# A change to a kernel

A Trainium2 kernel in raw Bass. Each change is traced through the code before it is run; then its result is given, and at the end why.

## The inputs

From the reference program:

~~~python
kernel_name = 'mk_sandwich_d2_jaxref_r8_311a29'
~~~

The reference program's inputs, by name, type and shape:

~~~text
L0_attn_x: float32 [1, 1024, 512]
L0_attn_Wq: float32 [512, 512]
L0_attn_Wkv: float32 [512, 256]
L0_attn_Wo: float32 [512, 512]
L0_attn_bo: float32 [512]
L0_ffn_gate_t: int32 [1792, 512]
L0_ffn_up_t: int32 [1792, 512]
L0_ffn_down_t: int32 [512, 1792]
L0_ffn_gate_s: float32 [1792]
L0_ffn_up_s: float32 [1792]
L0_ffn_down_s: float32 [512]
L1_ffn_gate_w: float32 [1376, 512]
L1_ffn_up_w: float32 [1376, 512]
L1_ffn_down_w: float32 [512, 1376]
L1_ffn_gate_a: float32 [16, 512]
L1_ffn_gate_b: float32 [1376, 16]
L1_ffn_up_a: float32 [16, 512]
L1_ffn_up_b: float32 [1376, 16]
L1_ffn_down_a: float32 [16, 1376]
L1_ffn_down_b: float32 [512, 16]
~~~

## The kernel

This version passes the check below. Parts that the changes do not touch are left out, as marked.

~~~python
from contextlib import ExitStack
import concourse.bass as bass
from concourse import mybir
P = 128
T, D = 1024, 512
NT, ND = T // P, D // P
H, G, HD = 32, 8, 16
REP = H // G
TERMS = ((0, 0), (0, 1), (1, 0), (1, 1), (0, 2), (2, 0))
QROWS = HD * len(TERMS)
MROWS = 3
RING = 3
LEAD = 6
UNITS = REP * (NT // 2) * 3
NEG = -1.0e30
LN_EPS = 1.0e-5
FF0, FF1, RANK = 1792, 1376, 16
N0, N1 = FF0 // P, -(-FF1 // P)
TAIL = FF1 - (N1 - 1) * P
FF1P = N1 * P
LAGS = D // 2 + 1
TOPK = 6
SENT = -3.0e38
# ... lines 24 to 31 stand in the diff
def row_tile(pos):
    return NT - 1 - (pos - LEAD) % NT
def unit(pos, h, c):
    before = sum(REP * len(chunks(row_tile(i))) for i in range(pos))
    return before + len(chunks(row_tile(pos))) * h + c
def chunks(qt):
    if qt < NT // 2:
        return [(0, (qt + 1) * P, True)]
    return [(0, D, False), (D, (qt + 1) * P, True)]
EARLY_UNITS = REP * len(chunks(row_tile(0)))
AHEAD_UNITS = UNITS + unit(LEAD, 0, 0)
class Chain:
    def __init__(self, engine, sem, base=0):
        self.engine, self.sem, self.n = engine, sem, base
    def later(self, instruction):
        self.n = self.n + 1
        instruction.then_inc(self.sem, 1)
    def settle(self):
        self.engine.wait_ge(self.sem, self.n)
    def __call__(self, instruction):
        self.later(instruction)
        self.settle()
def build(nc, x_in, Wq, Wkv, Wo, bo, gate_t, up_t, down_t, gate_s, up_s, down_s,
          gate_w, up_w, down_w, gate_a, gate_b, up_a, up_b, down_a, down_b, dft, power, inverse, out):
    with ExitStack() as ctx:
        def sb(name, shape, dt=F32):
            return ctx.enter_context(nc.sbuf_tensor(name, shape, dt))
        def sem(name):
            return ctx.enter_context(nc.semaphore(name))
# ... lines 61 to 63 left out
        arena = sb("arena", [P, int(ARENA * 256)])
        def room(kib, shape, dt=F32):
            n = 1
            for k in shape:
                n *= k
            words = -(-n * (4 if dt in (F32, I32) else 2) // 4)
            start = int(kib * 256)
            assert start + words <= ARENA * 256
            v = arena[:, start:start + words]
            v = v if dt == F32 else v.bitcast(dt)
            names = "abcd"[:len(shape)]
            if len(shape) > 1:
                v = v.rearrange("p (" + " ".join(names) + ") -> p " + " ".join(names),
                                **{names[i]: shape[i] for i in range(len(shape))})
            return v
# ... lines 79 to 81 left out
        w0g = room(37, [ND, FF0], F16)
        w0u = room(51, [ND, FF0], F16)
# ... lines 84 to 87 left out
        ctxt = room(152, [ND, T])
        wo = room(168, [ND, D])
        osb = room(176, [T])
        recb = room(180, [T])
        ctxn = room(184, [T])
        vall = room(188, [NT, G, HD])
        junk = room(192, [REP, D], BF16)
        vcur = room(196, [NT, 32])
        strip = room(197, [D], BF16)
        wq = room(80, [ND, D])
        wkv = room(88, [ND, 2 * G * HD])
        wk = room(92, [ND, P])
        xnt = room(96, [ND, T])
        xn = room(152, [NT, D])
        prep_p = [room(at, [2, D]) for at in (28, 32, 128, 132)]
# ... lines 103 to 114 stand in the diff
        w1g = room(80, [2, ND, FF1], F16)
        w1u = room(101.5, [2, ND, FF1], F16)
        xt = room(123, [NCH, 2, ND, CH], F16)
        y = room(139, [SUB, D])
        u_sb = room(143, [2, CH])
        sg = room(145, [2, CH])
        hs = room(147, [2, CH])
        hid = room(149, [2, 2, CH], F16)
        top = room(151, [SUB, 8])
        wspec = room(152, [ND, CH])
        wback = room(152, [SUB, D])
        sqp = room(156, [2, 2, ND, CH], F16)
        wt = room(164, [2, ND, CH], F16)
        sq = room(168, [2, 2, CH])
        corr = room(172, [SUB, D + 2])
        expc = room(176.25, [SUB, D])
        nat = room(180.25, [2, SUB, 2, D], F16)
# ... lines 132 to 140 left out
        mv = sb("mv", [P, NT, 2])
        var = sb("var", [P, NT])
        rstd = sb("rstd", [P, NT])
        nw = sb("nw", [P, 3, NT])
# ... lines 145 to 151 left out
        ps = ctx.enter_context(nc.psum_tensor("ps", [P, 8, 512], F32))
        def s_bank(g, u):
            if isinstance(g, int) and EARLY_UNITS <= UNITS * g + u < AHEAD_UNITS:
                return ps[:, (UNITS * g + u) % 4, :]
            return ps[:, u % 2, :]
        st_bank = lambda n: ps[:, 2 + 2 * (n % 2):4 + 2 * (n % 2), :]
        o_bank = ps[:, 6:8, :]
# ... lines 159 to 169 left out
        pieces_stored = [sem("pieces_stored0"), sem("pieces_stored1")]
        kt_loaded, qt_loaded, ones_ready = sem("kt_loaded"), sem("qt_loaded"), sem("ones_ready")
        s_ready, s_taken = sem("s_ready"), sem("s_taken")
        m3_ready, mt_ready, mt_stored, m_loaded = sem("m3_ready"), sem("mt_ready"), sem("mt_stored"), sem("m_loaded")
        st_ready, p_ready, masked, pv_done, vcur_ready = sem("st_ready"), sem("p_ready"), sem("masked"), sem("pv_done"), sem("vcur_ready")
        o_taken, den_stored, den_loaded = sem("o_taken"), sem("den_stored"), sem("den_loaded")
        rec_ready, rec_stored, rec_loaded = sem("rec_ready"), sem("rec_stored"), sem("rec_loaded")
        ctx_ready, ctx_stored, ctx_stored_last = sem("ctx_ready"), sem("ctx_stored"), sem("ctx_stored_last")
        out_done = sem("out_done")
        def rsqrt(link, n):
            v, r = var[:, 0:n], rstd[:, 0:n]
            link(nc.vector.tensor_scalar(r.bitcast(I32), v.bitcast(I32), -0.5, float(0x5F3759DF), ALU.mult, ALU.add))
            for _ in range(3):
                link(nc.vector.tensor_tensor(nw[:, 0, 0:n], r, r, ALU.mult))
                link(nc.vector.scalar_tensor_tensor(out=nw[:, 1, 0:n], in0=nw[:, 0, 0:n], scalar=-0.5, in1=v,
# ... lines 185 to 202 stand in the diff
        y_ready, y_free = sem("y_ready"), sem("y_free")
        tr_done = [sem(f"tr_done{j}") for j in range(4 * NCH)]
        nat_ready = sem("nat_ready")
        rows_loaded, late_row_loaded = sem("rows_loaded"), sem("late_row_loaded")
        scales0_loaded, scales0_ready = sem("scales0_loaded"), sem("scales0_ready")
        w0_cast = [sem(f"w0_cast{i}") for i in range(3)]
        w0_loaded = [sem(f"w0_loaded{i}") for i in range(3)]
        lora_added = sem("lora_added")
        lora_clear, lora_split, lora_stacked = sem("lora_clear"), sem("lora_split"), sem("lora_stacked")
        lora_w_loaded = [sem(f"lora_w_loaded{i}") for i in range(4)]
        lora_in, lora_ready, lora_taken = sem("lora_in"), sem("lora_ready"), sem("lora_taken")
        lora_stored = [sem(f"lora_stored{i}") for i in range(4)]
        prep_loaded = [sem(f"prep_loaded{b}") for b in range(4)]
        prep_done = sem("prep_done")
        prep_stored = [sem(f"prep_stored{b}") for b in range(4)]
        exps_ready, pw_stored, pw_loaded = sem("exps_ready"), sem("pw_stored"), sem("pw_loaded")
        prep_chain = sem("prep_chain")
# ... lines 220 to 226 stand in the diff
        f_ready, f_taken, sq_ready, sqh_ready, sqp_ready, c_ready = (
            sem("f_ready"), sem("f_taken"), sem("sq_ready"), sem("sqh_ready"), sem("sqp_ready"), sem("c_ready"))
        top_ready, e_ready = sem("top_ready"), sem("e_ready")
        corr_taken, b_ready, unfolded = sem("corr_taken"), sem("b_ready"), sem("unfolded")
        wf_ready, wf_taken, prod_ready, prodh_ready, prodp_ready = (
            sem("wf_ready"), sem("wf_taken"), sem("prod_ready"), sem("prodh_ready"), sem("prodp_ready"))
        f1_ready = sem("f1_ready")
        x_done, pick_done = sem("x_done"), sem("pick_done")
        w16_d = [dram("w0g_d", [FF0, D], F16), dram("w0u_d", [FF0, D], F16), dram("w0d_d", [D, FF0], BF16)]
        lora_d = dram("lora_d", [2, FF1, D])
        lorad_d = dram("lorad_d", [D, FF1])
        w1n_d = dram("w1n_d", [4, FF1, D], F16)
        w1dn_d = dram("w1dn_d", [2, D, FF1P], F16)
        pw_d = dram("pw_d", [FF1P])
        drow_d = dram("drow_d", [D])
# ... lines 242 to 253 left out
        rsum = sb("rsum", [P, 8])
        notdc = sb("notdc", [P, 1])
        NB = 2 * N1 + ND
        A_AT = (0, D, 2 * D)
        NA = 2 * D + FF1
        lora_a = room(112, [NA])
        lora_ares = room(122, [NA])
        lora_ap = room(37, [3, NA], BF16)
        lora_at = room(51.5, [NA], BF16)
        lora_bs = room(56.5, [NB, P], BF16)
        lora_bt = room(63, [NB, P], BF16)
        lora_b = room(69.5, [NB, RANK])
        lora_bres = room(71.25, [NB, RANK])
        lora_out = room(176, [4, D])
        lora_w = room(152, [4, D])
# ... lines 269 to 280 stand in the diff
            return 1, (n - FIRST1) // N1, (n - FIRST1) % N1
        def rows_of(n):
            layer, _, ht = place(n)
            return TAIL if layer and ht == N1 - 1 else P
        def is_last(n):
            layer, _, ht = place(n)
            return ht == (N0, N1)[layer] - 1
        def order_of(n):
            layer, c, _ = place(n)
            return NCH * layer + c
        def y_bank(k, i):
            return (6, 4)[k % 2] + i
        def height(m, n):
            return TAIL if m < 2 and n == N1 - 1 else P
        def sp_early(sp):
            sp.dma_start(sc0[:, 0, :], gate_s.rearrange("(n p) -> p n", p=P), allow_slow_non_contiguous=True).then_inc(scales0_loaded, 16)
            sp.dma_start(sc0[:, 1, :], up_s.rearrange("(n p) -> p n", p=P), allow_slow_non_contiguous=True).then_inc(scales0_loaded, 16)
            sp.dma_start(row_b[:, :], bo.rearrange("(a d) -> a d", a=1).broadcast_to([P, D])).then_inc(rows_loaded, 16)
# ... lines 299 to 305 stand in the diff
                sp.dma_start(lora_b[:, m * N1:(m + 1) * N1 - 1, :], b[0:full, :].rearrange("(n p) r -> p n r", p=P)).then_inc(lora_in, 16)
                sp.dma_start(lora_b[0:TAIL, (m + 1) * N1 - 1, :], b[full:FF1, :]).then_inc(lora_in, 16)
            sp.dma_start(lora_b[:, 2 * N1:NB, :], down_b.rearrange("(n p) r -> p n r", p=P)).then_inc(lora_in, 16)
            for at, a in zip(A_AT, (gate_a, up_a, down_a)):
                sp.dma_start(lora_a[0:RANK, at:at + a.shape[1]], a).then_inc(lora_in, 16)
        def sp_lora_stack(sp):
            sp.wait_ge(lora_split, 1)
            sp.dma_start_transpose(lora_bt[:, :, :], lora_bs.rearrange("p n c -> p (n c)")).then_inc(lora_stacked, 16)
            for t, (_, piece) in enumerate(TERMS):
                sp.dma_start(lora_at[RANK * t:RANK * (t + 1), :], lora_ap[0:RANK, piece, :]).then_inc(lora_stacked, 16)
        def lora_tile(w, m, n, j):
            if m < 2:
                return w[m][n * P:n * P + height(m, n), :]
            return w[2][n * P:(n + 1) * P, j * (FF1 // 4):(j + 1) * (FF1 // 4)]
        def sp_weights0(sp, i):
# ... lines 321 to 329 left out
        def hidden_store(sp, ht, then_load=None):
# ... lines 331 to 335 left out
        def down_load(sp, o):
            sp.dma_start(prep_dp, lorad_d[o * P:(o + 1) * P, :]).then_inc(pd_loaded, 16)
# ... lines 338 to 355 left out
        def w1d_transposes(sp, n0, n1, loaded):
            for piece in range(2):
                sp.dma_start_transpose(w1d[:, piece, n0:n1, :], w1dn_d[piece, :, n0 * P:n1 * P]).then_inc(w1_loaded[loaded], 16)
        def sp_rest(sp):
            transposes(sp, "attn", 0)
            sp.wait_ge(o_ready, SUB * NCH)
            sp.dma_start(row_late, bo.rearrange("(a d) -> a d", a=1).broadcast_to([P, D])).then_inc(late_row_loaded, 16)
            transposes(sp, "attn", 1)
            transposes(sp, "attn", 2)
            sp.wait_ge(o_free, SUB * 3)
            sp.dma_start(row_b[:, :], down_s.rearrange("(a d) -> a d", a=1).broadcast_to([P, D])).then_inc(rows_loaded, 16)
            hidden_store(sp, 8, 10)
            hidden_store(sp, 9)
            hidden_store(sp, 10)
            sp.wait_ge(exps_ready, 1)
            sp.dma_start(pw_d.rearrange("(n p) -> p n", p=P), pw1[:, :], allow_slow_non_contiguous=True).then_inc(pw_stored, 16)
# ... lines 372 to 377 stand in the diff
            transposes(sp, "ffn", 0)
            w1_transpose(sp, w1g[:, 1], 1, 0)
            transposes(sp, "attn", 3)
            down_store(sp, 0)
            w1_transpose(sp, w1u[:, 0], 2, 1)
            down_store(sp, 1)
            transposes(sp, "lags", 0)
            transposes(sp, "ffn", 1)
            down_store(sp, 2)
            down_store(sp, 3)
            sp.wait_ge(f1_ready, 1)
            sp.dma_start(drow_d.rearrange("(n p) -> p n", p=P), f1[:, :], allow_slow_non_contiguous=True).then_inc(drow_stored, 16)
            sp.wait_ge(pd_stored, 16 * ND)
            w1_transpose(sp, w1u[:, 1], 3, 1)
# ... lines 392 to 403 left out
            transposes(sp, "rolled", 2)
            transposes(sp, "lags", 3)
            out_store(sp, 0)
            transposes(sp, "rolled", 3)
            for c in range(1, NCH):
                out_store(sp, c)
            sp.wait_ge(out_done, 16 * NCH)
        W1D_CUT = 5
        def out_store(sp, c):
            sp.wait_ge(x_done, c + 1)
            sp.dma_start(out[0].rearrange("(t p) d -> p t d", p=P)[:, SUB * c:SUB * (c + 1), :],
                         x[:, SUB * c:SUB * (c + 1), :]).then_inc(out_done, 16)
        def moments(link):
            link.settle()
# ... lines 418 to 425 stand in the diff
                                                   ALU.subtract, ALU.mult))
            link.settle()
        def shifted(link, c, to, first=False):
            was = shift[:, SUB * c:SUB * (c + 1)]
            link(nc.vector.scalar_tensor_tensor(out=was if first else moved[:, :], in0=mv[:, 0:SUB, 0], scalar=-1.0, in1=rstd[:, 0:SUB],
                                                op0=ALU.mult, op1=ALU.mult))
            if not first:
                link(nc.vector.tensor_tensor(to, was, moved[:, :], ALU.add))
        def row_stats(link, of):
            for i in range(SUB):
                link.later(nc.vector.bn_stats(stats[:, i, :], of[:, i, :]))
        def added(link, c, first=False):
            for i in range(SUB):
                xi = x[:, SUB * c + i, :]
                link.later(nc.vector.scalar_tensor_tensor(out=xi, in0=y[:, i, :], scalar=rstd[:, i:i + 1], in1=xi,
                                                          op0=ALU.mult, op1=ALU.add))
# ... lines 442 to 444 left out
            link(nc.vector.tensor_scalar(rstd[:, 0:SUB], rstd[:, 0:SUB], XS, None, ALU.mult))
        def normalised_rows(link, c):
            normalised(link, x[:, SUB * c:SUB * (c + 1), :])
        def after_attention(dve, link, c):
            for i in range(SUB):
# ... lines 450 to 452 left out
                nc.vector.tensor_tensor(y[:, i, :], ps[:, OUT_BANK[c] + i, :], bias, ALU.add).then_inc(o_free, 1)
                dve.wait_ge(o_free, n + 1)
                link.later(nc.vector.bn_stats(stats[:, i, :], y[:, i, :]))
# ... lines 456 to 459 left out
        def scaled_rows(dve, link, k):
            for i in range(SUB):
                n = SUB * k + i
                dve.wait_ge(y_ready, n + 1)
                nc.vector.tensor_tensor(y[:, i, :], ps[:, y_bank(k, i), :], row_b[:, :], ALU.mult).then_inc(y_free, 1)
                dve.wait_ge(y_free, n + 1)
                link.later(nc.vector.bn_stats(stats[:, i, :], y[:, i, :]))
# ... lines 467 to 481 left out
            moments(link)
            added(link, c)
            normalised_rows(link, c)
            pieces(dve, link, use_of("rolled", c))
        def last_norm(dve, link, c):
            dve.wait_ge(drow_loaded, 16)
            scaled_rows(dve, link, NCH + c)
            moments(link)
            shifted(link, c, moved[:, :])
            for i in range(SUB):
                link.later(nc.vector.tensor_scalar(y[:, i, :], y[:, i, :], rstd[:, i:i + 1], moved[:, i:i + 1], ALU.mult, ALU.add))
            link.settle()
            xc = x[:, SUB * c:SUB * (c + 1), :]
            nc.vector.tensor_tensor(xc, xc, y, ALU.add).then_inc(x_done, 1)
# ... lines 496 to 515 stand in the diff
            dve.wait_ge(unfolded, c + 1)
        def pieces(dve, link, use):
            if use > 1:
                dve.wait_ge(tr_done[use - 2], 16 * SUB)
            for i in range(SUB):
                link.later(nc.vector.tensor_copy(nat[:, use % 2, i, 0, :], y[:, i, :]))
            link.settle()
            for i in range(SUB):
                nc.vector.tensor_tensor(nat[:, use % 2, i, 1, :], y[:, i, :], nat[:, use % 2, i, 0, :], ALU.subtract).then_inc(nat_ready, 1)
            dve.wait_ge(nat_ready, SUB * (use + 1))
        def exponent(link, to, of, least):
            link(nc.vector.tensor_scalar(to.bitcast(I32), of.bitcast(I32), EXPONENT, None, ALU.bitwise_and))
            link(nc.vector.tensor_scalar(to, to, least, None, ALU.max))
        def inverse_of(link, to, of, shift):
            link(nc.vector.tensor_scalar(to.bitcast(I32), of.bitcast(I32), -1.0, float((254 + shift) << 23), ALU.mult, ALU.add))
        def lora_pieces(dve, link):
# ... lines 532 to 536 left out
            link.later(nc.vector.tensor_copy(p[:, :, slots[0][0], :], b))
            link(nc.vector.tensor_copy(ap[0], a))
            link.later(nc.vector.tensor_tensor(r, b, p[:, :, slots[0][0], :], ALU.subtract))
            link(nc.vector.tensor_tensor(ar, a, ap[0], ALU.subtract))
            link.later(nc.vector.tensor_copy(p[:, :, slots[1][0], :], r))
            link(nc.vector.tensor_copy(ap[1], ar))
            link.later(nc.vector.tensor_tensor(p[:, :, slots[2][0], :], r, p[:, :, slots[1][0], :], ALU.subtract))
            for piece in range(2):
                for t in slots[piece][1:]:
                    link.later(nc.vector.tensor_copy(p[:, :, t, :], p[:, :, slots[piece][0], :]))
            link.settle()
            nc.vector.tensor_tensor(ap[2], ar, ap[1], ALU.subtract).then_inc(lora_split, 1)
# ... lines 549 to 563 left out
        def hidden_tiles(dve, tiles):
            for ht in tiles:
# ... lines 566 to 576 left out
                for m in range(2):
                    chain.later(nc.vector.tensor_scalar(q[0:h, 2 * m, :], p[:, m, :], ie1[0:h, m, :], None, ALU.mult))
                chain.settle()
                for m in range(2):
                    nc.vector.scalar_tensor_tensor(out=q[0:h, 2 * m + 1, :], in0=p[:, m, :], scalar=ie1[0:h, m, :],
                                                   in1=q[0:h, 2 * m, :], op0=ALU.mult, op1=ALU.subtract).then_inc(prep_done, 1)
# ... lines 583 to 590 left out
        def prepare_down(dve, link, o):
            v, e, ie, high, low = prep_dp, f1[:, o:o + 1], ie1[:, 0, :], prep_dn[:, 0, 0:FF1], prep_dn[:, 1, 0:FF1]
            if o == 0:
                link(nc.vector.memset(prep_dn[:, :, FF1:FF1P], 0.0))
# ... lines 595 to 602 left out
            link(nc.vector.tensor_scalar(high, v, ie, None, ALU.mult))
            nc.vector.scalar_tensor_tensor(out=low, in0=v, scalar=ie, in1=high, op0=ALU.mult, op1=ALU.subtract).then_inc(pd_done, 1)
# ... lines 605 to 607 left out
        def peaks(dve, link, c):
            if c == 0:
                link(nc.vector.memset(corr[:, :, D:D + 2], SENT))
            for i in range(SUB):
                k = SUB * c + i
                dve.wait_ge(c_ready, k + 1)
                cr, p = corr[:, i, :], ps[:, 2 + i, :]
                link.later(nc.vector.tensor_scalar(cr[:, 0:LAGS], p[:, 0:LAGS], 2.0 ** -14, None, ALU.mult))
                nc.vector.tensor_scalar(cr[:, LAGS:D], p[:, D - LAGS:0:-1], 2.0 ** -14, None, ALU.mult).then_inc(corr_taken, 1)
                link.settle()
# ... lines 618 to 635 left out
        def spectra(dve, link, c):
            dve.wait_ge(wf_taken, 2 * (c + 1))
            dve.wait_ge(sqp_ready, 2 * (c + 1))
            half = ND // 2
            t = y.rearrange("p i (a n) -> p (i a) n", a=2)
            for j in range(half):
                a, b = spec[c % 2][:, j, :], spec[c % 2][:, half + j, :]
                al, be = wspec[:, j, :], wspec[:, half + j, :]
                link.later(nc.vector.tensor_tensor(t[:, 0, :], a, al, ALU.mult))
                link.later(nc.vector.tensor_tensor(t[:, 1, :], b, be, ALU.mult))
                link.later(nc.vector.tensor_tensor(t[:, 2, :], a, be, ALU.mult))
                link.later(nc.vector.tensor_tensor(t[:, 3, :], b, al, ALU.mult))
                link.settle()
                if j == 0:
                    link.later(nc.vector.scalar_tensor_tensor(out=a, in0=t[:, 1, :], scalar=notdc[:, 0:1], in1=t[:, 0, :],
                                                              op0=ALU.mult, op1=ALU.add))
                    link(nc.vector.tensor_tensor(b, t[:, 2, :], t[:, 3, :], ALU.subtract))
                    nc.vector.tensor_copy(b[0:1, :], t[0:1, 1, :]).then_inc(prod_ready, 1)
                else:
                    link.later(nc.vector.tensor_tensor(a, t[:, 0, :], t[:, 1, :], ALU.add))
                    nc.vector.tensor_tensor(b, t[:, 2, :], t[:, 3, :], ALU.subtract).then_inc(prod_ready, 1)
                    link.settle()
                dve.wait_ge(prod_ready, half * c + j + 1)
# ... lines 659 to 708 left out
        def lora_take(act, k):
            m, n, _ = lora_jobs[k]
            h, w = (height(m, n), D) if m < 2 else (P, FF1 // 4)
# ... lines 712 to 714 left out
            nc.scalar.copy(lora_out[0:h, k % 4, 0:w], ps[0:h, lora_bank(k), 0:w]).then_inc(lora_taken, 1)
# ... lines 716 to 727 left out
        def act_rest(act):
            act.wait_ge(scales0_ready, 1)
            for n in range(TILES):
                for c in range(NCH):
                    if n == ROWS_AT[c]:
                        spectrum_take(act, c)
                    if n == LAGS_AT[c]:
                        lag_terms(act, c)
                    if n == SPEC_AT[c]:
                        weight_spectrum_take(act, c)
                    if n == PROD_AT[c]:
                        product_high(act, c)
                    if n == BACK_AT[c]:
# ... lines 741 to 745 left out
        def act_tile(act, n):
            layer, _, ht = place(n)
# ... lines 748 to 752 left out
            nc.scalar.activation(sg[0:h, b, :], ps[0:h, b, 0:CH], ACT.Silu, scale=gate[0:h, ht:ht + 1]).then_inc(sg_ready, 1)
            nc.scalar.activation(u_sb[0:h, b, :], ps[0:h, b, CH:2 * CH], ACT.Copy, scale=up[0:h, ht:ht + 1]).then_inc(gu_free, 1)
# ... lines 755 to 760 left out
        def halves(bank):
            return ps[:, bank, :].rearrange("p (f n) -> p f n", f=2)
        def spectrum_take(act, c):
            if c >= 2:
                act.wait_ge(prodp_ready, 2 * (c - 1))
            for j in range(2):
# ... lines 767 to 773 left out
                nc.scalar.copy(sqp[:, c % 2, 0, 2 * j:2 * j + 2, :], sq[:, j]).then_inc(sqh_ready, 1)
# ... lines 775 to 791 left out
        def product_high(act, c):
            act.wait_ge(c_ready, SUB * (c + 1))
            for j in range(2):
                act.wait_ge(prod_ready, 2 * c + j + 1)
                nc.scalar.copy(sqp[:, c % 2, 0, j:ND:2, :], spec[c % 2][:, j:ND:2, :]).then_inc(prodh_ready, 1)
        def back_take(act, c):
            act.wait_ge(sums_ready, c + 1)
            for i in range(SUB):
                k = SUB * c + i
                act.wait_ge(b_ready, k + 1)
                nc.scalar.activation(wback[:, i, :], ps[:, 2 + i, :], ACT.Copy, scale=rsum[:, k:k + 1]).then_inc(back_taken, 1)
        def pool_lora(pool):
            for k, (m, n, j) in enumerate(lora_jobs):
                h, w = (height(m, n), D) if m < 2 else (P, FF1 // 4)
                pool.wait_ge(lora_taken, k + 1)
                pool.wait_ge(lora_w_loaded[k % 4], 16 * (k // 4 + 1))
                nc.gpsimd.tensor_tensor(lora_out[0:h, k % 4, 0:w], lora_out[0:h, k % 4, 0:w], lora_w[0:h, k % 4, 0:w],
                                        ALU.add).then_inc(lora_added, 1)
        def pool_rest(pool):
            for n in range(TILES):
                for c in range(NCH):
                    if n == ROWS_AT[c]:
                        power_low(pool, c)
                    if n == PROD_AT[c]:
# ... lines 816 to 820 left out
        def power_low(pool, c):
            for j in range(2):
                pool.wait_ge(sqh_ready, 2 * c + j + 1)
                nc.gpsimd.tensor_tensor(sqp[:, c % 2, 1, 2 * j:2 * j + 2, :], sq[:, j], sqp[:, c % 2, 0, 2 * j:2 * j + 2, :],
                                        ALU.subtract).then_inc(sqp_ready, 1)
        def product_low(pool, c):
            for j in range(2):
                pool.wait_ge(prodh_ready, 2 * c + j + 1)
                nc.gpsimd.tensor_tensor(sqp[:, c % 2, 1, j:ND:2, :], spec[c % 2][:, j:ND:2, :], sqp[:, c % 2, 0, j:ND:2, :],
                                        ALU.subtract).then_inc(prodp_ready, 1)
# ... lines 831 to 838 left out
        def pool_low(pool, n):
            h, b = rows_of(n), n % 2
            pool.wait_ge(hi_ready, n + 1)
            nc.gpsimd.tensor_tensor(hid[0:h, 1, b, :], hs[0:h, b, :], hid[0:h, 0, b, :], ALU.subtract).then_inc(hid_ready, 1)
        TWO = ((0, 0), (0, 1))
        THREE = ((0, 0), (0, 1), (1, 0))
        def lora_job(pe, k, m, n, j):
# ... lines 846 to 850 left out
            h, w = (height(m, n), D) if m < 2 else (P, FF1 // 4)
            nc.tensor.matmul(ps[0:h, lora_bank(k), 0:w], lora_bt[0:QROWS, m * N1 + n, 0:h],
                             lora_at[0:QROWS, A_AT[m] + j * w:A_AT[m] + (j + 1) * w], start=True, stop=True).then_inc(lora_ready, 1)
        OUT_BANK = (4, 6, 4, 2)
        def pe_rest(pe):
# ... lines 856 to 858 left out
            def out_rows(c, i, chunks_of_ctx):
                for kt in chunks_of_ctx:
                    last = nc.tensor.matmul(ps[:, OUT_BANK[c] + i, :], ctxt[:, kt, (SUB * c + i) * P:(SUB * c + i + 1) * P], wo[:, kt, :],
# ... lines 862 to 880 left out
            for n in range(TILES):
                for c in range(NCH):
                    if n == ROWS_AT[c]:
                        rows_spectrum(pe, c)
                    if n == CORR_AT[c]:
                        correlate(pe, c)
                    if n == SPEC_AT[c]:
                        weight_spectra(pe, c)
                    if n == BACK_AT[c]:
# ... lines 890 to 893 left out
            pe_down(pe, TILES - 2)
            pe_down(pe, TILES - 1)
        STAGES = sorted([(at[c], s, c) for s, at in enumerate((ROWS_AT, CORR_AT, SPEC_AT, BACK_AT)) for c in range(NCH)])
        def banks_free(pe, stage, c):
            at = [(s, k) for _, s, k in STAGES].index((stage, c))
            if at == 0:
                pe.wait_ge(o_free, SUB * 4)
            else:
                _, before, k = STAGES[at - 1]
                pe.wait_ge((sq_ready, corr_taken, wf_taken, back_taken)[before], 2 * (k + 1))
        def folded(ft):
            return [(n, kt) for n, (f, kt) in enumerate(FORWARD) if f == ft]
        def forward(pe, x_of, ready):
            for ft in range(ND):
# ... lines 908 to 914 stand in the diff
        def correlate(pe, c):
            pe.wait_ge(sqp_ready, 2 * (c + 1))
            banks_free(pe, 1, c)
            for i in range(SUB):
                product(pe, ps[:, 2 + i, 0:LAGS], lambda w, kt: sqp[:, c % 2, w, kt, i * P:(i + 1) * P],
                        lambda r, kt: pow_sb[:, r, kt, :], c_ready)
        def weight_spectra(pe, c):
            pe.wait_ge(tr_done[use_of("lags", c)], 16 * SUB)
# ... lines 923 to 934 stand in the diff
                    last = nc.tensor.matmul(to, lhs(w, kt), rhs(r, kt), start=(kt, w, r) == (parts[0], 0, 0),
                                            stop=(kt, w, r) == (parts[-1], 1, 0))
            if ready:
                last.then_inc(ready, 1)
        def pe_hidden(pe, n):
            layer, c, ht = place(n)
            h, b = rows_of(n), n % 2
            if ht == 0:
                pe.wait_ge(tr_done[use_of(("attn", "rolled")[layer], c)], 16 * SUB)
            if n == FIRST1:
                pe.wait_ge(w1_loaded[0], 32)
                pe.wait_ge(w1_loaded[1], 32)
            if n >= 2:
                pe.wait_ge(gu_free, n - 1)
                pe.wait_ge(sg_ready, n - 1)
            terms = (TWO, THREE)[layer]
            for o in range(2):
                w = ((lambda p: w0g, lambda p: w0u), (lambda p: w1g[:, p], lambda p: w1u[:, p]))[layer][o]
                for kt in range(ND):
                    for t in terms:
                        last = nc.tensor.matmul(ps[0:h, b, CH * o:CH * (o + 1)], w(t[0])[:, kt, ht * P:ht * P + h], xt[:, c, t[1], kt, :],
                                                start=(kt, t) == (0, terms[0]), stop=(kt, t) == (ND - 1, terms[-1]))
            last.then_inc(gu_ready, 1)
        def pe_down(pe, n):
# ... lines 959 to 971 left out
            for i in range(SUB):
                for t in terms:
                    down = (w0d, w1d[:, t[1]])[layer]
                    last = nc.tensor.matmul(ps[:, y_bank(k, i), :], hid[0:h, t[0], b, i * P:(i + 1) * P], down[0:h, ht, :],
# ... lines 976 to 989 left out
        def load_q(sp, g):
            for s, (qp, _) in enumerate(TERMS):
# ... lines 992 to 1020 left out
        def ctx_store(sp, g, upper, stored=None):
# ... lines 1022 to 1025 left out
        def sp_group(sp, g, shape, upper=0, w0=None):
# ... lines 1027 to 1071 left out
        def row_max(dve, g, pos, first):
            qt = row_tile(pos)
            for h in range(REP):
                for c, (k0, k1, diagonal) in enumerate(chunks(qt)):
# ... lines 1076 to 1078 left out
                    if diagonal:
                        to = mx[:, h, qt:qt + 1] if c == 0 else mx2[:, h, qt - NT // 2:qt - NT // 2 + 1]
# ... lines 1081 to 1085 left out
                        nc.vector.tensor_tensor_reduce(
                            out=junk[:, h, 0:w], in0=s_bank(g, u)[:, 0:w], in1=strip[:, D - w:D], scale=1.0, scalar=3.0 * NEG,
                            op0=ALU.add, op1=ALU.max, accum_out=to).then_inc(s_taken, 1)
# ... lines 1089 to 1091 left out
        def max_pieces(dve, g):
            dve.wait_ge(s_taken, UNITS * (g + 1))
            n = Chain(dve, max_chain, 4 * g)
            half = NT // 2
            n(nc.vector.tensor_tensor(mx[:, :, half:NT], mx[:, :, half:NT], mx2[:, :, :], ALU.max))
# ... lines 1097 to 1100 left out
            n(nc.vector.scalar_tensor_tensor(out=mr[:, :, :], in0=mx[:, :, :], scalar=-1.0, in1=p3[:, 0],
                                             op0=ALU.mult, op1=ALU.subtract))
            n(nc.vector.tensor_copy(p3[:, 1], mr[:, :, :]))
            nc.vector.tensor_tensor(p3[:, 2], mr[:, :, :], p3[:, 1], ALU.subtract).then_inc(m3_ready, 1)
# ... lines 1105 to 1116 left out
        def dve_group(dve, g, shape):
            for kt in range(NT):
                to = ahead(g, kt, shape)
                if to:
                    row_max(dve, *to, False)
                    if to[1] == NT - 1:
                        max_pieces(dve, to[0])
# ... lines 1124 to 1142 left out
        def scores(pe, g, pos, h, c, first):
            qt = row_tile(pos)
            u = unit(pos, h, c)
            k0, k1, _ = chunks(qt)[c]
# ... lines 1147 to 1185 left out
        def pe_group(pe, g, shape):
            pe.wait_ge(m_loaded, 16 * (g + 1))
            for kt in range(NT):
                to = ahead(g, kt, shape)
                halves = 2 if kt < NT // 2 else 1
                for slot in range(REP * halves):
                    h, half = divmod(slot, halves)
                    if to:
                        scores(pe, *to, h, half, False)
                    scores_t(pe, g, kt, h, half if halves == 2 else 1, shape)
# ... lines 1196 to 1203 left out
        def _(sp):
            for half in range(2):
                sp.dma_start(x[:, 4 * half:4 * half + 4, :], x_in[0].rearrange("(t p) d -> p t d", p=P)[:, 4 * half:4 * half + 4, :]).then_inc(x_loaded[half], 16)
            sp.dma_start(wkv, Wkv.rearrange("(c p) n -> p c n", p=P)).then_inc(wkv_loaded, 16)
            sp.dma_start(wq, Wq.rearrange("(c p) n -> p c n", p=P)).then_inc(wq_loaded, 16)
            for upper in range(2):
                half = slice(upper * D // 2, (upper + 1) * D // 2)
                sp.dma_start(wo[upper * P // 2:(upper + 1) * P // 2, :, :],
                             Wo[half, :].rearrange("(c p) n -> p c n", p=P // 2)).then_inc(wo_loaded, 16)
# ... lines 1213 to 1215 left out
            for j in range(1 + ND):
# ... lines 1217 to 1220 left out
                if j == 0:
                    sp.wait_ge(pieces_stored[0], 48)
                    for s, (_, kp) in enumerate(TERMS):
# ... lines 1224 to 1255 left out
        def _(pool):
# ... lines 1257 to 1279 left out
        def _(dve):
            link = Chain(dve, dve_chain)
            link.later(nc.vector.memset(m3[:, :], 0.0))
# ... lines 1283 to 1286 left out
            for t in range(NT):
                if t == 4:
                    dve.wait_ge(x_loaded[1], 16)
                link.later(nc.vector.bn_stats(stats[:, t, :], x[:, t, :]))
            link.settle()
            for t in range(NT):
                link.later(nc.vector.bn_aggr(mv[:, t, :], stats[:, t, :]))
            link.settle()
            link(nc.vector.tensor_scalar(var[:, :], mv[:, :, 1], LN_EPS, None, ALU.add))
            rsqrt(link, NT)
            for t in range(NT):
                nc.vector.tensor_scalar(xn[:, t, :], x[:, t, :], mv[:, t, 0:1], rstd[:, t:t + 1],
                                        ALU.subtract, ALU.mult).then_inc(xn_ready, 1)
            lora_pieces(dve, link)
            for j in range(1 + ND):
# ... lines 1302 to 1306 left out
                nc.vector.tensor_tensor(res[:, b, :], ps[:, 2 + 2 * b:4 + 2 * b, :].rearrange("p b n -> p (b n)"), pc[0][:, b, :],
                                        ALU.subtract).then_inc(res_ready, 1)
                dve.wait_ge(res_ready, j + 1)
                link(nc.vector.tensor_copy(pc[1][:, b, :], res[:, b, :]))
                nc.vector.tensor_tensor(pc[2][:, b, :], res[:, b, :], pc[1][:, b, :], ALU.subtract).then_inc(pieces_ready, 1)
# ... lines 1312 to 1330 left out
        def _(act):
# ... lines 1332 to 1334 left out
            for t in range(NT):
                act.wait_ge(xnt_psum, t + 1)
                nc.scalar.copy(xnt[:, :, t * P:(t + 1) * P],
                               ps[:, t, :].rearrange("p (c q) -> p c q", c=ND)).then_inc(xnt_ready, 1)
            for j in range(1 + ND):
# ... lines 1340 to 1346 left out
                nc.scalar.copy(pc[0][:, b, :], ps[:, 2 + 2 * b:4 + 2 * b, :].rearrange("p b n -> p (b n)")).then_inc(piece0, 1)
                if j == 0:
                    act.wait_ge(v_psum, 1)
                    nc.scalar.copy(vall[:, :, :, :].rearrange("p t g d -> p (t g d)"),
                                   ps[:, 6:8, :].rearrange("p b n -> p (b n)")).then_inc(v_ready, 1)
# ... lines 1352 to 1362 left out
        def _(pe):
            pe.wait_ge(ident_ready, 1)
            for t in range(NT):
                pe.wait_ge(xn_ready, t + 1)
                for c in range(ND):
                    last = nc.tensor.transpose(ps[:, t, c * P:(c + 1) * P], xn[:, t, c * P:(c + 1) * P], ident[:, :])
# ... lines 1369 to 1372 left out
            def project(j, weights, between):
                for half in range(2):
                    for c in range(ND):
                        last = nc.tensor.matmul(ps[:, 2 + 2 * (j % 2) + half, :], weights(c), xnt[:, c, half * 512:(half + 1) * 512],
                                                start=c == 0, stop=c == ND - 1)
                        if (half, c) == (1, ND - 1):
                            last.then_inc(proj_psum, 1)
                        between(half * ND + c)
# ... lines 1381 to 1387 left out
            for t in range(NT):
                for c in range(ND):
                    last = nc.tensor.matmul(ps[:, 6 + t // 4, (t % 4) * P:(t % 4 + 1) * P], xnt[:, c, t * P:(t + 1) * P],
# ... lines 1391 to 1413 left out
                    lora_job(pe, k, *lora_jobs[k])
                    done += 1
            pe.wait_ge(lora_taken, len(lora_jobs))
            pe.wait_ge(s_taken, AHEAD_UNITS)
            pe.wait_ge(ones_ready, 1)
            for_groups(pe, pe_group)
            weighted(pe, G - 1, NT - 1, 0, 1)
            pe_rest(pe)
def tables():
    import numpy as np
    n, half = np.arange(D), D // 2
    def angle(a, b):
        return 2 * np.pi * (np.outer(a, b) % D) / D
    def in_pieces(a):
# ... lines 1428 to 1443 stand in the diff
_INS = ["L0_attn_x", "L0_attn_Wq", "L0_attn_Wkv", "L0_attn_Wo", "L0_attn_bo",
        "L0_ffn_gate_t", "L0_ffn_up_t", "L0_ffn_down_t", "L0_ffn_gate_s", "L0_ffn_up_s", "L0_ffn_down_s",
        "L1_ffn_gate_w", "L1_ffn_up_w", "L1_ffn_down_w", "L1_ffn_gate_a", "L1_ffn_gate_b",
        "L1_ffn_up_a", "L1_ffn_up_b", "L1_ffn_down_a", "L1_ffn_down_b"]
_OUTS = [((1, T, D), "float32")]
def kernel(**inputs):
    import numpy as _np
    import concourse.bacc as _bacc
    from concourse import mybir as _mybir
    from concourse.bass_utils import run_bass_kernel_spmd as _run
    nc = _bacc.Bacc("TRN2", target_bir_lowering=False, num_devices=1)
    arrays, args = {}, []
    def give(name, a):
        arrays[name] = a
# ... lines 1458 to 1460 left out
    for name, a in zip(("dft", "power", "inverse"), tables()):
# ... lines 1462 to 1467 left out
~~~

## The check

Each version is built for the chip and then run in the instruction-level simulator with its race detector on. The run must end, and the outputs must be finite and agree with the reference within bounds. A version can fail by a data race, a semaphore race, a deadlock, NaN or inf, wrong values, a read of memory that it has not written, or a refusal by the build. The simulator fills memory that was never written with NaN and refuses most reads of bytes that still belong to an earlier tile. The race detector takes semaphore waits and drains, with what follows from them, as order. Queue order serves between TensorE's matmuls and transposes, except in the row-tile case below; on another engine it does not order a compute instruction's write after an earlier compute instruction's read, whatever the distance. It also counts as data races, when nothing orders them, two engines on one PSUM bank and 32-partition quadrant, reads included; two matmuls from different row tiles of one tiling mode into one bank and quadrant; and two Pool instructions in which different Q7 cores both read or both write the same 16 partitions, the cores being counted from each operand's start partition. A wait on an engine's compute instruction covers its earlier compute instructions. Most reads of SBUF or PSUM bytes last written under another tensor's name are refused, padding included.

## Change 1, to the kernel above

~~~diff
--- before.py
+++ after.py
@@ -24,8 +24,8 @@
 PICKED = 3.0e38
 NCH, SUB = 4, 2
 CH = T // NCH
-FORWARD = ((0, 0), (0, 1), (1, 2), (2, 0), (2, 1), (3, 3))
-BACK = (((0, 0), (2, D // 2), 0, D // 2), ((1, D), D // 2, P), ((3, D + P), D // 2 + P, P))
+FORWARD = ((0, 0), (0, 1), (1, 2), (1, 3), (2, 0), (2, 1), (3, 2), (3, 3))
+BACK = (((0, 0), (2, D // 2), 0), ((1, D), (3, D + D // 2), D // 2))
 F32, F16, BF16, I32 = mybir.dt.float32, mybir.dt.float16, mybir.dt.bfloat16, mybir.dt.int32
 ALU = mybir.AluOpType
 ACT = mybir.ActivationFunctionType
@@ -103,12 +103,12 @@
         prep_n = [room(at, [4, D], F16) for at in (192, 198, 112, 116)]
         row_late = room(172, [D])
         prep_pw = room(188.25, [FF1])
-        prep_dp = room(193.625, [FF1])
+        prep_dp = room(112, [FF1])
         prep_dn = room(117.5, [2, FF1P], F16)
         dft_sb = room(16, [2, len(FORWARD), P], F16)
-        inv_sb = room(19, [2, D + D // 2], F16)
-        pow_sb = room(22, [2, ND, LAGS], F16)
-        odd = room(26.25, [SUB, D // 2])
+        pow_sb = room(20, [2, ND, LAGS], F16)
+        inv_sb = room(194, [2, 2 * D], F16)
+        high = room(24.25, [SUB, D // 2])
         picked = room(26.25, [D + 2])
         spec = [room(28.5, [ND, CH]), room(32.5, [ND, CH])]
         w1d = room(37, [2, N1, D], F16)
@@ -185,18 +185,6 @@
                                                     op0=ALU.mult, op1=ALU.mult))
                 link(nc.vector.scalar_tensor_tensor(out=r, in0=nw[:, 1, 0:n], scalar=1.5, in1=r,
                                                     op0=ALU.add, op1=ALU.mult))
-        def rsqrt_by_column(link, n):
-            v, r = var[:, 0:n], rstd[:, 0:n]
-            link(nc.vector.tensor_scalar(r.bitcast(I32), v.bitcast(I32), -0.5, float(0x5F3759DF - 0x40000000 - 0x400000), ALU.mult, ALU.add))
-            for _ in range(3):
-                for i in range(n):
-                    link.later(nc.vector.tensor_scalar(nw[:, 0, i:i + 1], r[:, i:i + 1], v[:, i:i + 1], r[:, i:i + 1],
-                                                       ALU.mult, ALU.mult))
-                link.settle()
-                for i in range(n):
-                    link.later(nc.vector.tensor_scalar(r[:, i:i + 1], nw[:, 0, i:i + 1], 1.5, r[:, i:i + 1],
-                                                       ALU.add, ALU.mult))
-                link.settle()
         XS, WS, TS = 2.0 ** 10, 2.0 ** 8, 2.0 ** 10
         EXPONENT = 0x7F800000
         o_ready, o_free = sem("o_ready"), sem("o_free")
@@ -220,7 +208,7 @@
         pd_loaded, pd_done, pd_stored = sem("pd_loaded"), sem("pd_done"), sem("pd_stored")
         drow_stored, drow_loaded = sem("drow_stored"), sem("drow_loaded")
         w1_loaded = [sem(f"w1_loaded{i}") for i in range(4)]
-        tables_loaded = sem("tables_loaded")
+        tables_loaded, inverse_loaded = sem("tables_loaded"), sem("inverse_loaded")
         sums_ready, back_taken = sem("sums_ready"), sem("back_taken")
         gu_ready, gu_free, sg_ready, hs_ready, hi_ready, hid_ready, down_done = (
             sem("gu_ready"), sem("gu_free"), sem("sg_ready"), sem("hs_ready"), sem("hi_ready"), sem("hid_ready"), sem("down_done"))
@@ -269,12 +257,12 @@
         lora_jobs = [(m, n, 0) for m in range(2) for n in range(N1)] + [(2, n, j) for n in range(ND) for j in range(4)]
         TILES = NCH * (N0 + N1)
         FIRST1 = NCH * N0
-        ROWS_AT = (26, 45, 64, 76)
-        CORR_AT = (28, 49, 65, 77)
-        LAGS_AT = (30, 53, 66, 78)
-        SPEC_AT = (39, 59, 71, 82)
-        PROD_AT = (43, 61, 73, 84)
-        BACK_AT = (47, 62, 74, 86)
+        ROWS_AT = (26, 46, 65, 77)
+        CORR_AT = (28, 49, 67, 78)
+        LAGS_AT = (33, 56, 69, 81)
+        SPEC_AT = (40, 61, 73, 85)
+        PROD_AT = (46, 64, 76, 87)
+        BACK_AT = (48, 65, 77, 88)
         def place(n):
             if n < FIRST1:
                 return 0, n // N0, n % N0
@@ -299,7 +287,6 @@
         def sp_tables(sp):
             sp.dma_start(dft_sb, dft.rearrange("i (c p) n -> p i c n", p=P)).then_inc(tables_loaded, 16)
             sp.dma_start(pow_sb, power.rearrange("i (c p) n -> p i c n", p=P)).then_inc(tables_loaded, 16)
-            sp.dma_start(inv_sb, inverse.rearrange("i p n -> p i n")).then_inc(tables_loaded, 16)
         def sp_lora(sp):
             full = (N1 - 1) * P
             for m, b in enumerate((gate_b, up_b)):
@@ -372,6 +359,7 @@
             for b in range(4):
                 sp.wait_ge(prep_stored[b], 16 * len(range(b, N1, 4)))
             down_load(sp, 0)
+            sp.dma_start(inv_sb, inverse.rearrange("i p n -> p i n")).then_inc(inverse_loaded, 16)
             sp.wait_ge(pw_stored, 16)
             sp.dma_start(prep_pw[:, :], pw_d[0:FF1].rearrange("(a n) -> a n", a=1).broadcast_to([P, FF1])).then_inc(pw_loaded, 16)
             w1_transpose(sp, w1g[:, 0], 0, 0)
@@ -418,8 +406,8 @@
             for i in range(SUB):
                 link.later(nc.vector.bn_aggr(mv[:, i, :], stats[:, i, :]))
             link.settle()
-            link(nc.vector.tensor_scalar(var[:, 0:SUB], mv[:, 0:SUB, 1], LN_EPS, -0.5, ALU.add, ALU.mult))
-            rsqrt_by_column(link, SUB)
+            link(nc.vector.tensor_scalar(var[:, 0:SUB], mv[:, 0:SUB, 1], LN_EPS, None, ALU.add))
+            rsqrt(link, SUB)
         def normalised(link, of):
             for i in range(SUB):
                 link.later(nc.vector.tensor_scalar(y[:, i, :], of[:, i, :], mv[:, i, 0:1], rstd[:, i:i + 1],
@@ -496,20 +484,13 @@
             dve.wait_ge(x_done, c + 1)
         H2 = D // 2
         def fold(link):
-            low, high = y[:, :, 0:H2], y[:, :, H2:D]
-            link.later(nc.vector.tensor_tensor(odd, low, high, ALU.subtract))
+            low, top_half = y[:, :, 0:H2], y[:, :, H2:D]
+            link(nc.vector.tensor_copy(high, top_half))
+            link(nc.vector.tensor_tensor(top_half, low, high, ALU.subtract))
             link(nc.vector.tensor_tensor(low, low, high, ALU.add))
-            rising, falling = odd[:, :, 1:P], odd[:, :, H2 - 1:P:-1]
-            link.later(nc.vector.tensor_tensor(y[:, :, H2 + 1:H2 + P], rising, falling, ALU.subtract))
-            link.later(nc.vector.tensor_tensor(y[:, :, H2 + P:D - 1], rising, falling, ALU.add))
-            link(nc.vector.tensor_copy(y[:, :, H2:D:H2 - 1], odd[:, :, 0:H2:P]))
         def unfold(dve, link, c):
-            z = wback
             dve.wait_ge(back_taken, SUB * (c + 1))
-            even, cosine, sine = z[:, :, 0:H2], z[:, :, H2 + 1:H2 + P], z[:, :, H2 + P:D - 1]
-            link.later(nc.vector.tensor_tensor(odd[:, :, 1:P], cosine, sine, ALU.add))
-            link.later(nc.vector.tensor_tensor(odd[:, :, H2 - 1:P:-1], sine, cosine, ALU.subtract))
-            link(nc.vector.tensor_copy(odd[:, :, 0:H2:P], z[:, :, H2:D:H2 - 1]))
+            even, odd = wback[:, :, 0:H2], wback[:, :, H2:D]
             link.later(nc.vector.tensor_tensor(y[:, :, 0:H2], even, odd, ALU.add))
             nc.vector.tensor_tensor(y[:, :, H2:D], even, odd, ALU.subtract).then_inc(unfolded, 1)
             link.settle()
@@ -908,7 +889,7 @@
                 product(pe, ps[:, 2 + ft // 2, CH * (ft % 2):CH * (ft % 2 + 1)], lambda w, k: dft_sb[:, w, k[0], :],
                         lambda r, k: x_of[:, r, k[1], :], ready if ft % 2 else None, folded(ft))
         def rows_spectrum(pe, c):
-            pe.wait_ge(tables_loaded, 48)
+            pe.wait_ge(tables_loaded, 32)
             pe.wait_ge(tr_done[use_of("ffn", c)], 16 * SUB)
             banks_free(pe, 0, c)
             forward(pe, xt[:, c], f_ready)
@@ -923,12 +904,13 @@
             banks_free(pe, 2, c)
             forward(pe, wt, wf_ready)
         def back(pe, c):
+            pe.wait_ge(inverse_loaded, 16)
             pe.wait_ge(prodp_ready, 2 * (c + 1))
             banks_free(pe, 3, c)
             for i in range(SUB):
-                for *parts, to, width in BACK:
-                    product(pe, ps[:, 2 + i, to:to + width], lambda w, k: sqp[:, c % 2, w, k[0], i * P:(i + 1) * P],
-                            lambda r, k: inv_sb[:, r, k[1]:k[1] + width], b_ready if to + width == D else None, parts)
+                for *parts, to in BACK:
+                    product(pe, ps[:, 2 + i, to:to + D // 2], lambda w, k: sqp[:, c % 2, w, k[0], i * P:(i + 1) * P],
+                            lambda r, k: inv_sb[:, r, k[1]:k[1] + D // 2], b_ready if to else None, parts)
         def product(pe, to, lhs, rhs, ready, parts=range(ND)):
             for kt in parts:
                 for w, r in THREE:
@@ -1428,16 +1410,16 @@
         high = a.astype(np.float16)
         return np.stack([high, (a - high).astype(np.float16)])
     even, odd = 2 * np.arange(P), 2 * np.arange(P) + 1
-    low, rising, falling = n[:half], n[:P], n[1:P + 1]
+    low = n[:half]
     cosines, sines = np.cos(angle(low, even)), np.sin(angle(low, even))
     sines[:, 0] = np.cos(angle(low, [half]))[:, 0]
-    forward = np.concatenate([cosines, np.cos(angle(rising, odd)), sines, np.sin(angle(falling, odd))], 0)
+    forward = np.concatenate([cosines, np.cos(angle(low, odd)), sines, np.sin(angle(low, odd))], 0)
     twice = np.where(even == 0, 1.0, 2.0)[:, None] / D
     nyquist = np.cos(angle([half], n))[0] / D
     power = [twice * np.cos(angle(even, n)), 2.0 / D * np.cos(angle(odd, n))]
     power = np.concatenate(power + [2.0 / D * np.cos(angle(even, n)), power[1]], 0)
     back = np.concatenate([twice * np.cos(angle(even, low)), -2.0 / D * np.sin(angle(even, low)),
-                           2.0 / D * np.cos(angle(odd, rising)), -2.0 / D * np.sin(angle(odd, falling))], 1)
+                           2.0 / D * np.cos(angle(odd, low)), -2.0 / D * np.sin(angle(odd, low))], 1)
     power[half] = nyquist
     back[0, half:D] = nyquist[:half]
     return in_pieces(forward * 2.0 ** 10), in_pieces(power[:, :LAGS] * 2.0 ** 18), in_pieces(back * 2.0 ** 18)
~~~

### Trace

1. The diff, in order.
 - `FORWARD` grows from 6 to 8 pairs, and `BACK` becomes two half-width entries.
 - `prep_dp` moves from 193.625 to 112, `pow_sb` to 20, `inv_sb` to 194 (now 2*D wide). `odd` is replaced by `high` at 24.25.
 - `rsqrt_by_column` goes and `moments` calls `rsqrt`.
 - `inverse_loaded` is new, and `inv_sb` loads after `down_load(sp, 0)`.
 - Six stage tuples change.
 - `fold` and `unfold` lose the reversed slices.
 - The `tables_loaded` wait becomes 32, `back` waits for `inverse_loaded`, and `tables()` changes its rows.

2. Transform shapes. `dft_sb` holds 2·8·128 fp16 = 4096 B, at 16 to 20 KiB. `forward` stacks four blocks of 256 rows, so it has 1024 rows or 8 chunks. `folded(1)` gives (2,2),(3,3), the odd cosines on the difference half in xt chunks 2 and 3. `folded(3)` gives (6,2),(7,3). `back` has 4·256 = 1024 columns. `BACK[1]` uses spectrum chunks 1 and 3 at columns 512 and 768, writes bank columns 256 to 511 and signals `b_ready`. `*parts, to` leaves a list whose first member matches the start test. Sign check: odd frequencies flip half a period later, so even+odd and even-odd are right. This closes.

3. Low tables. `pow_sb` is 2·4·257·2 = 4112 B, 20 to 24.016 KiB. `high` is 2 KiB, 24.25 to 26.25. `picked` starts at 26.25, so none overlap. `fold` copies the top half to `high`, settles, writes low-high over the top half, settles, then adds in place. `link(...)` increments and waits each time, so the reads have their order. The local `high` in `prepare_down` shadows nothing there. `unfold` writes y after `back_taken`, with `link.settle()` behind it as before.

4. `rsqrt(link, SUB)`: var now holds variance+eps, positive. The seed and three Newton steps are those already used for xn, and every step settles. The mathematics is the ordinary form, so this closes.

5. Table waits. Two loads of 16 remain on `tables_loaded`, so 32 is the full count. `inv_sb` has its own semaphore, and `back` waits for 16, which the Trainium skill gives as the value at which all data has landed.

6. `inv_sb` space: 2·1024·2 = 4096 B, 194 to 198. `prep_n[0]` is 192 to 196. The SP queue has waited for every `prep_stored`, so its stores are complete. `prep_pw` takes 5504 B from 188.25 and ends at 193.625, below 194. `vcur` and `strip` (196 to 198) belong to attention; the preceding `sp.wait_ge(o_free, SUB * 3)` follows that work. Among the printed rooms this closes.

7. `prep_dp` space: 1376·4 = 5504 B = 5.375 KiB, 112 to 117.375. `prep_dn` begins at 117.5, so they are disjoint. `prep_n[2]` and `[3]` (112 to 120) are released by the `prep_stored` waits. Does it meet a weight? `w1u = room(101.5, [2, ND, FF1], F16)`: each piece is 4·1376·2 = 11008 B = 10.75 KiB. Piece 0 covers 101.5 to 112.25, and piece 1 covers 112.25 to 123. So `prep_dp` shares 112 to 112.25, 256 B, with piece 0. It holds the last 128 fp16 columns of kt=3 there and the first 64 words of `prep_dp`.

8. Is that strip separated in time? The SP order is `down_store(sp, 0)`, `w1_transpose(sp, w1u[:, 0], 2, 1)`, `down_store(sp, 1)`, and later `down_store` 2 and 3. Only piece 1 comes after `sp.wait_ge(pd_stored, 16 * ND)`. `down_load` writes `prep_dp` once for each o = 0..3. The bodies of `down_store` and `w1_transpose` are left out. The store for o=1 is itself the transpose's successor, so rows for o=1, 2, 3 must pass through `prep_dp` about or after the transpose. If load 1 is issued in `down_store(0)`, it is in flight or being read by VectorE when the transpose writes 112 to 112.25. If it comes later, it writes bytes that the transpose is still writing. The Trainium skill states that two DMAs on one queue are not ordered without the completion semaphore. No printed wait on `w1_loaded[1]` stands on SP before the later loads. At the old address, 193.625, no such overlap existed. This is a fault: two unordered accesses, and the surviving weights would be damaged too.

9. Stage tuples. The first trips are R0=26, C0=28, S0=40, R1=46, B0=48, C1=49, S1=61. The PE loop runs c inside n, so R1 to B0 keeps its order. Ties now occur: `BACK_AT[1]` = `ROWS_AT[2]` = 65, and `BACK_AT[2]` = `ROWS_AT[3]` = 77. Do `STAGES` and program order agree? Sorting (at, s, c) places (65,0,2) before (65,3,1). PE at n=65 visits c=1 first and calls `back(pe, 1)`. There `banks_free(pe, 3, 1)` finds rows 2 as predecessor and waits for `sq_ready` >= 6. `spectrum_take` for c=0 and 1 supplies 4 by its two-j loop, and the next two need `rows_spectrum(pe, 2)`, which PE issues only after this wait. That is a self-made cycle: a deadlock at n=65.

10. Which comes first? The SP queue performs `transposes(sp, "ffn", 1)` after the w1u piece 0 transpose and `down_store(1)`. `rows_spectrum(pe, 1)` at n=46 waits for `tr_done` of that use. Therefore the transpose is issued before PE can pass n=46, well before it reaches n=65. At least loads 1 and 2 should meet the transposed strip before the stall.

11. Remaining places. CORR and LAGS order holds: C1=49, LAGS 56, S1=61, PROD 64, B1=65. The last is B3=88, below TILES=100.

12. Weighing. Two faults stand. The 256 B overlap of `prep_dp` with `w1u[:, 0]` is met earlier in the run, though two bodies around it are unprinted. The tie at n=65 would stop the run later. A detector that reports an access when it happens should name the race first; a deadlock is the strong alternative. The forecast is a data race.

Verdict before the run: it fails with a data race (chance of passing: 3 in 100).

### Result

The version failed with a data race.

~~~text
RaceCondition: Single-core race (core 0)
WRITE(arena) without proper synchronization with prior op WRITE(arena) that updates pd_loaded to 32, but this WRITE only waited on pd_loaded >= 16. Both are SDMA packets (numbered per (queue, engine) ring, over the whole run, in the order their producers registered them): prior is packets on HWDGE queue of SP (qSPDynamicHW) engines 0,1,2,3,4,5,6,7,8,9,10,11,12,13,14,15 (#251 on engine 0); current is packets on HWDGE queue of SP (qSPDynamicHW) engines 0,1,2,3,4,5,6,7,8,9,10,11,12,13,14,15 (#252 on engine 0): the two DMAs spray these bytes over their engines differently (or the simulator does no [cut]
Prior Instruction I-468 :  SP DMACopy out=[dt.float32@arena_set+28672:[[51840, 128], [1, 1376]]] in=[dt.float32@lorad_d_set+176128:[[1376, 128], [1, 1376]]] queue=qSPDynamicHW mode=Copy oob_is_err=True cce_op=AluOpType.bypass single_packet=False ant_dge_precooked=True  update:S[pd_loaded]+=16
Current Instruction I-469 :  SP DmaTransposeAnt out=[dt.float16@arena_set+51968:[[103680, 128], [1376, 4], [1, 1376]]] in=[dt.float16@w1n_d_set+1409024:[[512, 1376], [1, 512]]] tile_src_rows=16 tile_src_cols=128  update:S[w1_loaded1]+=16
~~~

## Trying a fix

Step 8 found it: I-468 loads row block 1 (offset 176128 = 128·1376) at word 28672, 112 KiB; I-469 writes `w1u[:, 0]` from 101.5 KiB. That transpose can go behind the wait for all `pd_stored` counts. Step 9's `STAGES` tie needs PE's order, c before stage.

~~~diff
--- before.py
+++ after.py
@@ -368,5 +368,4 @@
             transposes(sp, "attn", 3)
             down_store(sp, 0)
-            w1_transpose(sp, w1u[:, 0], 2, 1)
             down_store(sp, 1)
             transposes(sp, "lags", 0)
@@ -377,4 +376,5 @@
             sp.dma_start(drow_d.rearrange("(n p) -> p n", p=P), f1[:, :], allow_slow_non_contiguous=True).then_inc(drow_stored, 16)
             sp.wait_ge(pd_stored, 16 * ND)
+            w1_transpose(sp, w1u[:, 0], 2, 1)
             w1_transpose(sp, w1u[:, 1], 3, 1)
             transposes(sp, "rolled", 0)
@@ -875,5 +875,6 @@
             pe_down(pe, TILES - 2)
             pe_down(pe, TILES - 1)
-        STAGES = sorted([(at[c], s, c) for s, at in enumerate((ROWS_AT, CORR_AT, SPEC_AT, BACK_AT)) for c in range(NCH)])
+        STAGES = sorted([(at[c], s, c) for s, at in enumerate((ROWS_AT, CORR_AT, SPEC_AT, BACK_AT)) for c in range(NCH)],
+                        key=lambda stage: (stage[0], stage[2], stage[1]))
         def banks_free(pe, stage, c):
             at = [(s, k) for _, s, k in STAGES].index((stage, c))
~~~

After `sp.wait_ge(pd_stored, 16 * ND)` the last block is stored, so `prep_dp` has been read; `w1u[:, 1]` relies on that wait already. `w1_loaded[1]` still reaches 32 before `FIRST1`. At 65 and 77 the new key puts `back` ahead of the next rows, as PE issues them, and rows wait for `back_taken`. No space total changes. The unprinted SP and DVE order remains the main risk, but both repairs fit the printed order, so a pass is likely. Chance of passing: 83 in 100.

The patched version passed the check.

The run confirms the reordered program in the simulator; the patched version was not run on a chip. Moving `w1_transpose(sp, w1u[:, 0], 2, 1)` cures the race, and gives up that transpose's overlap with the down preparation. That `prep_dp` has been read by then rests on the left-out body of `down_store`. An address for `prep_dp` clear of `w1u` and of every other room in use at that time would also serve. No run tested the `STAGES` hunk alone, so it is not proven.

## Why change 1 failed

The deciding rule: without a wait that shows the earlier DMA complete, even within one ring a write is not ordered after an earlier write, and nothing is ordered across engines. Before the change, `prep_dp` lay clear of `w1u`.

A chip would be harmed (not run): either order of the writes can damage the o = 1 rows (if VectorE has not yet read them) or the weights, and loads 2 and 3 overwrite `w1u` while layer 1 still needs it.

The trace in hindsight. Step 7's overlap, carried through the queue order in step 8, decided it. Step 8 left open whether load 1 is issued in `down_store(0)`, a left-out body; I-468 directly before I-469 settles that it comes before the transpose. Step 3 is false where it says the local `high` in `prepare_down` "shadows nothing there": it hides the outer `high = room(24.25, [SUB, D // 2])`, harmlessly, inside that function.

No run showed the second fault, step 9's wait for `sq_ready` 6 at n = 65, which rests partly on left-out increments. The patched version keeps the ties in the tuples, and its `STAGES` key lists them in the order in which PE issues them.

To carry over. When a buffer in a hand-laid arena moves, compute its end and every neighbour's end in bytes, sub-pieces included, then check, on the bytes that two of them share, that each write to one comes after the other's earlier writes and last use by an order that holds, such as a completion wait. The place in a DMA queue does not put a write after an earlier write.
